# A change to a kernel

A Trainium2 kernel in Tile for eight cores. Each change is traced through the code before it is run; then its result is given, and at the end why.

## The inputs

From the reference program:

~~~python
kernel_name = 'mk_decoder_preln_d1_seqx_r4_133749'
~~~

The reference program's inputs, by name, type and shape, before any split over the cores:

~~~text
x: bfloat16 [8, 256, 512]
ctx_2048: bfloat16 [8, 256, 512]
L0_attn_Wq: bfloat16 [512, 2048]
L0_attn_Wk: bfloat16 [512, 512]
L0_attn_Wv: bfloat16 [512, 512]
L0_attn_Wo: bfloat16 [2048, 512]
L0_attn_bo: bfloat16 [512]
L0_xattn_ssm_kernel: bfloat16 [32, 512]
L0_xattn_D: bfloat16 [32]
L0_ffn_w_gate_up: bfloat16 [4096, 512]
L0_ffn_w_proj: bfloat16 [512, 2048]
~~~

## The kernel

This version passes the check below.

~~~python
import math
import ml_dtypes
import numpy as np
import concourse.bass as bass
import concourse.tile as tile
from concourse import mybir
from concourse.kernels.custom_comms.mesh import tile_mesh_allgather_device
F32 = mybir.dt.float32
BF = mybir.dt.bfloat16
I16 = mybir.dt.int16
ALU = mybir.AluOpType
ACTF = mybir.ActivationFunctionType
AX = mybir.AxisListType
GROUPS = [list(range(8))]
NTZ = 3
def input_shard_spec():
    eight = ("core_a", "core_b", "hbm")
    return {
        "x": (eight, None, None),
        "ctx_2048": (eight, None, None),
        "L0_ffn_w_gate_up": (eight, None),
        "L0_ffn_w_proj": (None, eight),
    }
def _consts():
    bf = ml_dtypes.bfloat16
    d = np.arange(128) % 64
    inv = 1.0 / 10000.0 ** ((d // 2 * 2) / 64.0)
    ang = inv[:, None] * np.arange(256)[None, :]
    cs = np.stack([np.cos(ang), np.cos(ang), np.sin(ang), np.sin(ang)], 1)
    rot = np.zeros((128, 128), np.float32)
    for i in range(64):
        rot[2 * i + 1, 2 * i] = -1.0
        rot[2 * i, 2 * i + 1] = 1.0
    ident = np.eye(128, dtype=np.float32)
    pt_ = np.zeros((128, 128), np.float32)
    pw_ = np.zeros((128, 128), np.float32)
    for i in range(128):
        pt_[i, i % 8 * 16 + i // 8] = 1.0
        pw_[i, i % 64 * 2 + i // 64] = 1.0
    mats = np.concatenate([rot, ident, pt_, pw_], 1).astype(bf)
    slope = 2.0 ** (-(np.arange(1, 33) * 8.0 / 32))
    pos = np.arange(256.0)
    def split(v):
        hi = v.astype(np.float32).astype(bf)
        lo = (v - hi.astype(np.float64)).astype(np.float32).astype(bf)
        return hi, lo
    qa = np.zeros((4, 32, 256), bf)
    ka = np.zeros((4, 8, 256), bf)
    sh, sl = split(slope)
    bh, bl = split(-slope[:, None] * pos[None, :])
    qa[0], qa[1] = sh[:, None], sl[:, None]
    qa[2], qa[3] = bh, bl
    ka[0] = ka[1] = pos.astype(bf)[None, :]
    ka[2] = ka[3] = np.ones(256, bf)
    return cs.astype(bf), mats, qa, ka
def kernel(tc: tile.TileContext, ins: dict, outs: list) -> None:
    nc = tc.nc
    cs_np, rot_np, qa_np, ka_np = _consts()
    cs_d = nc.inline_tensor(cs_np, name="c_cs")
    rot_d = nc.inline_tensor(rot_np, name="c_rot")
    qa_d = nc.inline_tensor(qa_np, name="c_qa")
    ka_d = nc.inline_tensor(ka_np, name="c_ka")
    x, ctx = ins["x"], ins["ctx_2048"]
    Wq, Wk, Wv, Wo, bo = (ins["L0_attn_" + n] for n in ("Wq", "Wk", "Wv", "Wo", "bo"))
    ker, Dv = ins["L0_xattn_ssm_kernel"], ins["L0_xattn_D"]
    wgu, wpr = ins["L0_ffn_w_gate_up"], ins["L0_ffn_w_proj"]
    out = outs[0]
    V, S, G, T, Y = nc.vector, nc.scalar, nc.gpsimd, nc.tensor, nc.sync
    kpad_d = nc.dram_tensor("kpad", [32, 640], BF)
    with (
        tc.sbuf_pool(name="st", bufs=1) as P1,
        tc.sbuf_pool(name="tmp", bufs=2) as P2,
        tc.psum_pool(name="pj", bufs=2) as PJ,
        tc.psum_pool(name="sc", bufs=2) as SC,
        tc.psum_pool(name="cx", bufs=2) as CX,
    ):
        def t1(shape, dt, name, tag=None):
            return P1.tile(shape, dt, name=name, tag=tag or name)
        def load(tile_ap, src):
            Y.dma_start(out=tile_ap, in_=src)
        xs = t1([128, 2, 512], BF, "xs")
        load(xs[:], x[0].rearrange("(b p) d -> p b d", p=128))
        gun = t1([128, 4, 512], BF, "gun", "f2")
        load(gun[:], wgu.rearrange("(b p) d -> p b d", p=128))
        mats = t1([128, 512], BF, "mats")
        S.dma_start(out=mats[:], in_=rot_d[:, :])
        rot, idb, ptok, pwt = (mats[:, k * 128:(k + 1) * 128] for k in range(4))
        wk = t1([128, 4, 512], BF, "wk", "f0")
        load(wk[:], Wk.rearrange("(b p) c -> p b c", p=128))
        wpn = t1([128, 4, 256], BF, "wpn", "h0")
        load(wpn[:], wpr.rearrange("(b p) h -> p b h", p=128))
        cs = t1([128, 4, 256], BF, "cs", "h3")
        load(cs[:], cs_d[:, :, :])
        cos2, sin2 = cs[:, 0:2, :], cs[:, 2:4, :]
        wqv = Wq.rearrange("(b p) c -> p b c", p=128)
        wq = [t1([128, 4, 512], BF, f"wq{c}", f"w{c}") for c in range(4)]
        qr = t1([68, 32, 256], BF, "qr", "big1")
        kr = t1([68, 8, 256], BF, "kr")
        load(wq[0][:], wqv[:, :, 0:512])
        S.dma_start(out=qr[64:68], in_=qa_d[:, :, :])
        S.dma_start(out=kr[64:68], in_=ka_d[:, :, :])
        kp = t1([32, 640], BF, "kp")
        dsb = t1([32, 1], BF, "dsb")
        S.dma_start(out=kp[:, 128:640], in_=ker[:, :])
        S.dma_start(out=dsb[:], in_=Dv.rearrange("(p o) -> p o", o=1))
        wv = t1([128, 4, 512], BF, "wv", "f1")
        load(wv[:], Wv.rearrange("(b p) c -> p b c", p=128))
        load(wq[1][:], wqv[:, :, 512:1024])
        cxn = t1([128, 2, 512], BF, "cxn", "h1")
        load(cxn[:], ctx[0].rearrange("(b p) d -> p b d", p=128))
        bob = t1([1, 512], BF, "bob")
        S.dma_start(out=bob[:], in_=bo.rearrange("(o c) -> o c", o=1))
        for c in range(2, 4):
            load(wq[c][:], wqv[:, :, c * 512:(c + 1) * 512])
        neg30 = t1([128, 1], F32, "neg30")
        V.memset(neg30[:], -30.0)
        mhalf = t1([128, 1], F32, "mhalf")
        V.memset(mhalf[:], -0.5)
        o2048 = t1([128, 1], BF, "o2048")
        V.memset(o2048[:], 1.0 / 2048)
        v1 = t1([128, 2, 8, 65], BF, "v1")
        G.memset(v1[:, :, :, 64:65], 1.0)
        ones1 = t1([1, 128], BF, "ones1")
        G.memset(ones1[:], 1.0)
        G.memset(kp[:, 0:128], 0.0)
        def layernorm(src, dst, flat=None):
            bs = P2.tile([128, 6], F32, name="bs")
            V.bn_stats(out=bs[:], in_=src if flat is None else flat)
            mv = P2.tile([128, 2], F32, name="mv")
            V.bn_aggr(out=mv[:], in_=bs[:])
            ve = P2.tile([128, 1], F32, name="ve")
            V.tensor_scalar(out=ve[:], in0=mv[:, 1:2], scalar1=1e-5, scalar2=None, op0=ALU.add)
            rs = P2.tile([128, 1], F32, name="rs")
            G.tensor_tensor(out=rs[:], in0=ve[:], in1=mhalf[:, 0:1], op=ALU.pow)
            V.tensor_scalar(out=dst, in0=src, scalar1=mv[:, 0:1], scalar2=rs[:], op0=ALU.subtract, op1=ALU.mult)
        def cxtile(shape, dt, name):
            return CX.tile(shape, dt, name=name, tag="cx")
        xnT = t1([128, 4, 256], BF, "xnT")
        for b in range(2):
            xn = P2.tile([128, 512], BF, name="xn")
            layernorm(xs[:, b], xn[:])
            pt = PJ.tile([128, 4, 128], BF, name="pt", tag="pj")
            for d in range(4):
                T.transpose(out=pt[:, d], in_=xn[:, d * 128:(d + 1) * 128], identity=idb)
            (V.tensor_copy if b else S.copy)(out=xnT[:, :, b * 128:(b + 1) * 128], in_=pt[:])
        def rope(ps, dst_even, dst_odd):
            qb = P2.tile([128, 2, 256], BF, name="qb", bufs=3)
            S.copy(out=qb[:], in_=ps[:])
            pr = PJ.tile([128, 2, 256], F32, name="pr", tag="pj")
            T.matmul(out=pr[:], lhsT=rot, rhs=qb[:], start=True, stop=True)
            ta = P2.tile([128, 2, 256], BF, name="ta", bufs=3)
            G.tensor_tensor(out=ta[:], in0=qb[:], in1=cos2, op=ALU.mult)
            tb = P2.tile([128, 2, 256], BF, name="tb")
            V.tensor_tensor(out=tb[:], in0=pr[:], in1=sin2, op=ALU.mult)
            V.tensor_tensor(out=dst_even, in0=ta[0:64], in1=tb[0:64], op=ALU.add)
            V.tensor_tensor(out=dst_odd, in0=ta[64:128], in1=tb[64:128], op=ALU.add)
        krv = kr[0:64].rearrange("p (b t) s -> p t b s", t=2)
        for half in range(2):
            pk = PJ.tile([128, 2, 256], F32, name="pk", tag="pj")
            for j in range(2):
                blk = half * 2 + j
                for d in range(4):
                    T.matmul(out=pk[:, j], lhsT=wk[:, d, blk * 128:(blk + 1) * 128], rhs=xnT[:, d], start=(d == 0), stop=(d == 3))
            rope(pk, krv[:, 0, half * 2:half * 2 + 2], krv[:, 1, half * 2:half * 2 + 2])
        def vproj(b):
            pv = PJ.tile([128, 8, 64], F32, name="pv", tag="pj")
            for d in range(4):
                T.matmul(out=pv[:], lhsT=xnT[:, d, b * 128:(b + 1) * 128], rhs=wv[:, d], start=(d == 0), stop=(d == 3))
            S.copy(out=v1[:, b, :, 0:64], in_=pv[:])
        qrv = qr[0:64].rearrange("p (b t) s -> p t b s", t=2)
        ctxT = t1([128, 16, 2, 128], BF, "ctxT")
        rden = t1([128, 2, 32], F32, "rden")
        def qproj(g):
            pq = PJ.tile([128, 2, 256], F32, name="pq", tag="pj")
            for j in range(2):
                blk = g * 2 + j
                for d in range(4):
                    T.matmul(out=pq[:, j], lhsT=wq[blk // 4][:, d, blk % 4 * 128:(blk % 4 + 1) * 128], rhs=xnT[:, d], start=(d == 0), stop=(d == 3))
            rope(pq, qrv[:, 0, g * 2:g * 2 + 2], qrv[:, 1, g * 2:g * 2 + 2])
        def attn(g, sb):
            nt = sb + 1
            s_ = slice(sb * 128, sb * 128 + 128)
            ps = SC.tile([128, 2, 4, 128], F32, name="ps", tag="sc")
            for tb in range(nt):
                T.matmul(out=ps[:, tb], lhsT=kr[:, g, tb * 128:(tb + 1) * 128], rhs=qr[:, 4 * g:4 * g + 4, s_], start=True, stop=True)
            S.activation(out=ps[:, 0:nt], in_=ps[:, 0:nt], func=ACTF.Tanh, scale=1.0 / 240)
            pT = P2.tile([128, 2, 4, 128], BF, name="pT", bufs=2)
            S.activation(out=pT[:, 0:nt], in_=ps[:, 0:nt], func=ACTF.Exp, scale=30.0, bias=neg30[:])
            G.affine_select(out=pT[:, sb], in_=pT[:, sb], pattern=[[0, 4], [1, 128]], compare_op=ALU.is_ge, fill=0.0, base=0, channel_multiplier=-1)
            pc = cxtile([128, 4, 65], F32, "pc")
            for h in range(4):
                for tb in range(nt):
                    T.matmul(out=pc[:, h], lhsT=pT[:, tb, h], rhs=v1[:, tb, g], start=(tb == 0), stop=(tb == nt - 1))
            rd = rden[:, sb, 4 * g:4 * g + 4]
            V.reciprocal(out=rd, in_=pc[:, :, 64])
            cn = P2.tile([128, 256], BF, name="cn")
            V.tensor_tensor(
                out=cn[:].rearrange("p (h e) -> p h e", h=4),
                in0=pc[:, :, 0:64], in1=rd.unsqueeze(2).to_broadcast([128, 4, 64]), op=ALU.mult)
            px = cxtile([128, 2, 128], BF, "px")
            for j in range(2):
                T.transpose(out=px[:, j], in_=cn[:, j * 128:(j + 1) * 128], identity=ptok)
            (V.tensor_copy if sb else S.copy)(out=ctxT[:, 2 * g:2 * g + 2, sb], in_=px[:])
        mine = t1([128, 3072], BF, "mine")
        qz = t1([128, 2, 24, 64, 2], BF, "qz", "kvmk")
        mk, sg = qz[:, 0], qz[:, 1]
        wsc = t1([128, 2, 48], BF, "wsc")
        wblocks = [(gun[:, b], 4 * b, 4) for b in range(4)] + [(wpn[:, 2 * b:2 * b + 2].rearrange("p b h -> p (b h)"), 16 + 4 * b, 4) for b in range(2)]
        def quant_in():
            for src, k0, n in wblocks:
                sv = src.rearrange("p (k g e) -> p k g e", g=2, e=64)
                S.activation(out=mk[:, k0:k0 + n].rearrange("p k e g -> p k g e"), in_=sv, func=ACTF.Abs)
                S.activation(out=sg[:, k0:k0 + n].rearrange("p k e g -> p k g e"), in_=sv, func=ACTF.Sign)
        def quant_sum():
            pa = cxtile([128, 48], F32, "pabs")
            for e in range(64):
                T.matmul(out=pa[:], lhsT=idb, rhs=mk[:, :, e], start=(e == 0), stop=(e == 63))
            V.tensor_scalar(out=wsc[:, 0], in0=pa[:], scalar1=1.0 / 64, scalar2=1e-8, op0=ALU.mult, op1=ALU.max)
            V.tensor_scalar(out=wsc[:, 1], in0=wsc[:, 0], scalar1=0.5, scalar2=None, op0=ALU.mult)
        def quant_blocks(k0):
            def sc_(i):
                return wsc[:, i, 2 * k0:2 * k0 + 8].rearrange("p (k o g) -> p k o g", o=1, g=2).to_broadcast([128, 4, 64, 2])
            m_, s_ = mk[:, k0:k0 + 4], sg[:, k0:k0 + 4]
            V.tensor_tensor(out=m_, in0=m_, in1=sc_(1), op=ALU.is_gt)
            V.tensor_tensor(out=s_, in0=s_, in1=sc_(0), op=ALU.mult)
            V.tensor_tensor(out=s_, in0=s_, in1=m_, op=ALU.mult)
        sgf = sg.rearrange("p k e g -> p k (e g)")
        mg = mine[:, 0:2048].rearrange("p (d r) -> p d r", d=4)
        mw = mine[:, 2048:3072].rearrange("p (k d) -> p k d", k=2)
        every = t1([128, 8, 3072], BF, "every")
        def quant_t(dst, k, k0, n, ident):
            px = cxtile([128, 4, 128], BF, "pxq")
            for b in range(4):
                T.transpose(out=px[:, b], in_=sgf[:, k0 + b * n + k], identity=ident)
            (S.copy if k % 2 else V.tensor_copy)(out=dst[:, k].rearrange("p (b r) -> p b r", b=4), in_=px[:])
        V.tensor_tensor(out=kp[:, 128:129], in0=kp[:, 128:129], in1=dsb[:], op=ALU.add)
        Y.dma_start(out=kpad_d[:, :], in_=kp[:])
        cT = t1([128, 4, 16, 32], BF, "cT")
        kv = t1([128, 4, 5, 8, 32], BF, "kv")
        Wc = t1([128, 4, 40, 32], BF, "Wc")
        tzs = {}
        def tload(c):
            tz = P2.tile([128, 4, 512], BF, name="tz", bufs=NTZ)
            load(tz[:], bass.AP(kpad_d, c * 4 * 640 + 1, [[1, 128], [640, 4], [1, 512]]))
            tzs[c] = tz
        def convprep():
            for b in range(2):
                px = cxtile([128, 4, 128], BF, "pxc")
                cxr = P2.tile([128, 4, 128], BF, name="cxr", tag="xn")
                src = cxn[:, b]
                G.tensor_copy(out=cxr[:], in_=bass.AP(src.tensor, src.offset + 127, [list(src.ap[0]), [128, 4], [-1, 128]]))
                for d in range(4):
                    T.transpose(out=px[:, d], in_=cxr[:, d], identity=idb)
                V.tensor_copy(out=cT[:, :, 0:8, b * 16:(b + 1) * 16], in_=px[:].rearrange("p d (h i) -> p d i h", i=8))
            V.tensor_copy(out=cT[:, :, 8:16], in_=cT[:, :, 0:8])
            for dl in range(5):
                (V if dl < 2 else G).tensor_tensor(out=kv[:, :, dl], in0=cT[:, :, 0:8], in1=cT[:, :, dl:dl + 8], op=ALU.mult)
        def conv(c):
            tz = tzs[c]
            for h2 in range(2):
                pcv = PJ.tile([128, 2, 4, 40], F32, name="pcv", tag="pj")
                h0 = c * 4 + h2 * 2
                for h in range(2):
                    for lag in range(4):
                        T.matmul(out=pcv[:, h, lag:4], lhsT=tz[:, h2 * 2 + h, lag * 128:(lag + 1) * 128], rhs=kv[:, 0:4 - lag, :, :, h0 + h].rearrange("p b e i -> p b (e i)"), start=(lag == 0), stop=(lag == 3))
                V.tensor_copy(out=Wc[:, :, :, h0:h0 + 2].rearrange("p b e h -> p h b e"), in_=pcv[:])
        wov = Wo.rearrange("(b p) c -> p b c", p=128)
        wo = []
        def wload(c):
            w = t1([128, 4, 512], BF, f"wo{c}", f"w{c}")
            load(w[:], wov[:, c * 4:(c + 1) * 4])
            wo.append(w)
        for c in range(NTZ):
            tload(c)
        quant_in()
        for g in range(8):
            qproj(g)
            if g == 0:
                vproj(0)
            attn(g, 0)
            if g == 0:
                quant_sum()
            if g == 1:
                vproj(1)
            if 1 <= g < 5:
                quant_blocks(4 * (g - 1))
            if g in (5, 6):
                quant_blocks(4 * g - 4)
                quant_t(mg, 2 * g - 10, 0, 4, pwt)
                quant_t(mg, 2 * g - 9, 0, 4, pwt)
        for k in range(2):
            quant_t(mw, k, 16, 2, idb)
        for c in range(4):
            wload(c)
        tile_mesh_allgather_device(tc, every[:, :, 0:2048], mine[:, 0:2048], "R p f -> S p R f", replica_groups=GROUPS)
        for c in range(NTZ, 8):
            tload(c)
        convprep()
        for g in range(8):
            attn(g, 1)
            conv(g)
        tile_mesh_allgather_device(tc, every[:, :, 2048:3072], mine[:, 2048:3072], "R p f -> S p R f", replica_groups=GROUPS)
        x2s, xfT = [], []
        def tail(sb):
            po = PJ.tile([128, 512], F32, name="po", tag="pj")
            T.matmul(out=po[:], lhsT=ones1[:], rhs=bob[:], start=True, stop=False)
            T.matmul(out=po[:], lhsT=ptok, rhs=xs[:, sb], start=False, stop=False)
            for blk in range(16):
                T.matmul(out=po[:], lhsT=ctxT[:, blk, sb], rhs=wo[blk // 4][:, blk % 4], start=False, stop=(blk == 15))
            xn = P2.tile([128, 512], BF, name="xn")
            layernorm(po[:], xn[:])
            pt = cxtile([128, 4, 128], BF, "ptq")
            for d in range(4):
                T.transpose(out=pt[:, d], in_=xn[:, d * 128:(d + 1) * 128], identity=idb)
            qn = t1([128, 4, 16, 16], BF, f"qn_{sb}")
            ptv = pt[:].rearrange("p d (i h) -> p d i h", i=8)
            V.tensor_copy(out=qn[:, :, 0:8], in_=ptv)
            S.copy(out=qn[:, :, 8:16], in_=ptv)
            hs_ = slice(sb * 16, sb * 16 + 16)
            prods = [(0, 0), (1, 1), (1, 0), (2, 1), (2, 0), (3, 1), (3, 0), (4, 1)]
            for k, (dl, fwd) in enumerate(prods):
                M = P2.tile([128, 4, 8, 16], BF, name="M", tag="ta", bufs=3)
                c0 = dl * 8
                if dl == 0 or fwd:
                    V.tensor_tensor(out=M[:], in0=Wc[:, :, c0:c0 + 8, hs_], in1=qn[:, :, dl:dl + 8], op=ALU.mult)
                else:
                    V.tensor_tensor(out=M[:, :, dl:8], in0=Wc[:, :, c0:c0 + 8 - dl, hs_], in1=qn[:, :, 0:8 - dl], op=ALU.mult)
                    V.tensor_tensor(out=M[:, :, 0:dl], in0=Wc[:, :, c0 + 8 - dl:c0 + 8, hs_], in1=qn[:, :, 8 - dl:8], op=ALU.mult)
                for lb in range(4):
                    T.matmul(out=po[:, lb * 128:(lb + 1) * 128], lhsT=M[:, lb].rearrange("p j h -> p (j h)"), rhs=idb, start=False, stop=(k == 7 and lb == 3), skip_group_check=True)
            xf = P2.tile([128, 512], BF, name="xf", tag="xn")
            layernorm(po[:].rearrange("p (k g e) -> p k g e", g=2, e=64), xf[:].rearrange("p (k e g) -> p k g e", g=2, e=64), po[:])
            x2 = t1([128, 512], F32, f"x2_{sb}", f"h{2 * sb + 1}")
            S.copy(out=x2[:], in_=po[:])
            pf = cxtile([128, 4, 128], BF, "ptf")
            for d in range(4):
                T.transpose(out=pf[:, d], in_=xf[:, d * 128:(d + 1) * 128], identity=idb)
            xT = t1([128, 4, 128], BF, f"xT_{sb}")
            S.copy(out=xT[:], in_=pf[:])
            x2s.append(x2)
            xfT.append(xT)
        eg = every[:, :, 0:2048].rearrange("p r (d c) -> p r d c", d=4)
        ep = every[:, :, 2048:3072].rearrange("p r (k d) -> p r k d", k=2)
        osb = t1([128, 2, 512], BF, "osb")
        def ffn(sb):
            hT = t1([128, 16, 128], BF, f"hT_{sb}", f"f{2 * sb}")
            hq = t1([128, 16, 128], BF, f"hq_{sb}", f"f{2 * sb + 1}")
            for q in range(4):
                pg = SC.tile([128, 2, 4, 128], F32, name="pg", tag="sc")
                for half in range(2):
                    for c in range(4):
                        for d in range(4):
                            T.matmul(out=pg[:, half, c], lhsT=eg[:, half * 4 + q, d, c * 128:(c + 1) * 128], rhs=xfT[sb][:, d], start=(d == 0), stop=(d == 3))
                sg_ = P2.tile([128, 4, 128], BF, name="sg_", tag="qb", bufs=3)
                S.activation(out=sg_[:], in_=pg[:, 0], func=ACTF.Silu)
                V.tensor_tensor(out=hT[:, 4 * q:4 * q + 4], in0=sg_[:], in1=pg[:, 1], op=ALU.mult)
                S.activation(out=hq[:, 4 * q:4 * q + 4], in_=hT[:, 4 * q:4 * q + 4], func=ACTF.Square)
            pf = PJ.tile([128, 512], F32, name="pf", tag="pj")
            for j in range(16):
                T.matmul(out=pf[:], lhsT=hT[:, j], rhs=ep[:, j // 2, j % 2], start=(j == 0), stop=(j == 15))
            pss = cxtile([128, 1], F32, "pss")
            for j in range(16):
                T.matmul(out=pss[:], lhsT=hq[:, j], rhs=o2048[:], start=(j == 0), stop=(j == 15))
            e1 = P2.tile([128, 1], F32, name="e1")
            V.tensor_scalar(out=e1[:], in0=pss[:], scalar1=float(np.finfo(np.float32).eps), scalar2=None, op0=ALU.add)
            iv = P2.tile([128, 1], F32, name="iv")
            G.tensor_tensor(out=iv[:], in0=e1[:], in1=mhalf[:, 0:1], op=ALU.pow)
            V.scalar_tensor_tensor(out=osb[:, sb], in0=pf[:], scalar=iv[:], in1=x2s[sb][:], op0=ALU.mult, op1=ALU.add)
        tail(0)
        tail(1)
        ffn(0)
        ffn(1)
        allo = t1([128, 8, 1024], BF, "allo", "big1")
        tile_mesh_allgather_device(tc, allo[:], osb[:].rearrange("p b d -> p (b d)"), "R p f -> S p R f", replica_groups=GROUPS)
        alv = allo[:].rearrange("p r (b d) -> p r b d", b=2)
        outv = out.rearrange("r (b h j) d -> j h r b d", b=2, j=8)
        for j in range(8):
            for b in range(2):
                Y.dma_start(out=outv[j, :, :, b], in_=alv[j * 16:(j + 1) * 16, :, b])
~~~

## The check

Each version is built for the chip and then run in the instruction-level simulator with its race detector on. The run must end, and the outputs must be finite and agree with the reference within bounds. A version can fail by a data race, a semaphore race, a deadlock, NaN or inf, wrong values, a read of memory that it has not written, or a refusal by the build. The simulator fills memory that was never written with NaN and refuses most reads of bytes that still belong to an earlier tile. Tile gives a tile its slot at its first write; tiles of one tag take their slots in the order in which the code first writes them, while other ready work may be reordered; a deadlock over slots is found when the kernel is built.

## Change 1, to the kernel above

~~~diff
--- before.py
+++ after.py
@@ -3,7 +3,7 @@
 import numpy as np
 import concourse.bass as bass
 import concourse.tile as tile
-from concourse import mybir
+from concourse import libnrt, mybir
 from concourse.kernels.custom_comms.mesh import tile_mesh_allgather_device
 F32 = mybir.dt.float32
 BF = mybir.dt.bfloat16
@@ -12,7 +12,7 @@
 ACTF = mybir.ActivationFunctionType
 AX = mybir.AxisListType
 GROUPS = [list(range(8))]
-NTZ = 3
+NTZ = 4
 def input_shard_spec():
     eight = ("core_a", "core_b", "hbm")
     return {
@@ -83,7 +83,7 @@
         gun = t1([128, 4, 512], BF, "gun", "f2")
         load(gun[:], wgu.rearrange("(b p) d -> p b d", p=128))
         mats = t1([128, 512], BF, "mats")
-        S.dma_start(out=mats[:], in_=rot_d[:, :])
+        load(mats[:], rot_d[:, :])
         rot, idb, ptok, pwt = (mats[:, k * 128:(k + 1) * 128] for k in range(4))
         wk = t1([128, 4, 512], BF, "wk", "f0")
         load(wk[:], Wk.rearrange("(b p) c -> p b c", p=128))
@@ -97,19 +97,19 @@
         qr = t1([68, 32, 256], BF, "qr", "big1")
         kr = t1([68, 8, 256], BF, "kr")
         load(wq[0][:], wqv[:, :, 0:512])
-        S.dma_start(out=qr[64:68], in_=qa_d[:, :, :])
-        S.dma_start(out=kr[64:68], in_=ka_d[:, :, :])
+        G.dma_start(out=qr[64:68], in_=qa_d[:, :, :])
+        G.dma_start(out=kr[64:68], in_=ka_d[:, :, :])
         kp = t1([32, 640], BF, "kp")
         dsb = t1([32, 1], BF, "dsb")
-        S.dma_start(out=kp[:, 128:640], in_=ker[:, :])
-        S.dma_start(out=dsb[:], in_=Dv.rearrange("(p o) -> p o", o=1))
+        G.dma_start(out=kp[:, 128:640], in_=ker[:, :])
+        G.dma_start(out=dsb[:], in_=Dv.rearrange("(p o) -> p o", o=1))
         wv = t1([128, 4, 512], BF, "wv", "f1")
         load(wv[:], Wv.rearrange("(b p) c -> p b c", p=128))
         load(wq[1][:], wqv[:, :, 512:1024])
         cxn = t1([128, 2, 512], BF, "cxn", "h1")
         load(cxn[:], ctx[0].rearrange("(b p) d -> p b d", p=128))
         bob = t1([1, 512], BF, "bob")
-        S.dma_start(out=bob[:], in_=bo.rearrange("(o c) -> o c", o=1))
+        G.dma_start(out=bob[:], in_=bo.rearrange("(o c) -> o c", o=1))
         for c in range(2, 4):
             load(wq[c][:], wqv[:, :, c * 512:(c + 1) * 512])
         neg30 = t1([128, 1], F32, "neg30")
@@ -135,6 +135,11 @@
             V.tensor_scalar(out=dst, in0=src, scalar1=mv[:, 0:1], scalar2=rs[:], op0=ALU.subtract, op1=ALU.mult)
         def cxtile(shape, dt, name):
             return CX.tile(shape, dt, name=name, tag="cx")
+        warm = t1([128, 512], BF, "warm", "h2")
+        V.memset(warm[:], 0.0)
+        pw = PJ.tile([128, 512], F32, name="pw", tag="pj")
+        for k in range(14):
+            T.matmul(out=pw[:], lhsT=warm[:, 0:128], rhs=warm[:], start=True, stop=True)
         xnT = t1([128, 4, 256], BF, "xnT")
         for b in range(2):
             xn = P2.tile([128, 512], BF, name="xn")
@@ -206,17 +211,18 @@
         mk, sg = qz[:, 0], qz[:, 1]
         wsc = t1([128, 2, 48], BF, "wsc")
         wblocks = [(gun[:, b], 4 * b, 4) for b in range(4)] + [(wpn[:, 2 * b:2 * b + 2].rearrange("p b h -> p (b h)"), 16 + 4 * b, 4) for b in range(2)]
-        def quant_in():
-            for src, k0, n in wblocks:
+        def quant_in(blks):
+            for src, k0, n in blks:
                 sv = src.rearrange("p (k g e) -> p k g e", g=2, e=64)
                 S.activation(out=mk[:, k0:k0 + n].rearrange("p k e g -> p k g e"), in_=sv, func=ACTF.Abs)
                 S.activation(out=sg[:, k0:k0 + n].rearrange("p k e g -> p k g e"), in_=sv, func=ACTF.Sign)
-        def quant_sum():
-            pa = cxtile([128, 48], F32, "pabs")
+        def quant_sum(k0, n):
+            pa = cxtile([128, 32], F32, "pabs")
             for e in range(64):
-                T.matmul(out=pa[:], lhsT=idb, rhs=mk[:, :, e], start=(e == 0), stop=(e == 63))
-            V.tensor_scalar(out=wsc[:, 0], in0=pa[:], scalar1=1.0 / 64, scalar2=1e-8, op0=ALU.mult, op1=ALU.max)
-            V.tensor_scalar(out=wsc[:, 1], in0=wsc[:, 0], scalar1=0.5, scalar2=None, op0=ALU.mult)
+                T.matmul(out=pa[:, 0:2 * n], lhsT=idb, rhs=mk[:, k0:k0 + n, e], start=(e == 0), stop=(e == 63))
+            c_ = slice(2 * k0, 2 * k0 + 2 * n)
+            V.tensor_scalar(out=wsc[:, 0, c_], in0=pa[:, 0:2 * n], scalar1=1.0 / 64, scalar2=1e-8, op0=ALU.mult, op1=ALU.max)
+            V.tensor_scalar(out=wsc[:, 1, c_], in0=wsc[:, 0, c_], scalar1=0.5, scalar2=None, op0=ALU.mult)
         def quant_blocks(k0):
             def sc_(i):
                 return wsc[:, i, 2 * k0:2 * k0 + 8].rearrange("p (k o g) -> p k o g", o=1, g=2).to_broadcast([128, 4, 64, 2])
@@ -228,11 +234,12 @@
         mg = mine[:, 0:2048].rearrange("p (d r) -> p d r", d=4)
         mw = mine[:, 2048:3072].rearrange("p (k d) -> p k d", k=2)
         every = t1([128, 8, 3072], BF, "every")
-        def quant_t(dst, k, k0, n, ident):
-            px = cxtile([128, 4, 128], BF, "pxq")
-            for b in range(4):
-                T.transpose(out=px[:, b], in_=sgf[:, k0 + b * n + k], identity=ident)
-            (S.copy if k % 2 else V.tensor_copy)(out=dst[:, k].rearrange("p (b r) -> p b r", b=4), in_=px[:])
+        def quant_t(dst, nk, k0, ident):
+            px = SC.tile([128, 4, 4, 128], BF, name="pxq", tag="sc")
+            for k in range(nk):
+                for b in range(4):
+                    T.transpose(out=px[:, k, b], in_=sgf[:, k0 + b * nk + k], identity=ident)
+                (S.copy if k % 2 else V.tensor_copy)(out=dst[:, k].rearrange("p (b r) -> p b r", b=4), in_=px[:, k])
         V.tensor_tensor(out=kp[:, 128:129], in0=kp[:, 128:129], in1=dsb[:], op=ALU.add)
         Y.dma_start(out=kpad_d[:, :], in_=kp[:])
         cT = t1([128, 4, 16, 32], BF, "cT")
@@ -251,10 +258,13 @@
                 G.tensor_copy(out=cxr[:], in_=bass.AP(src.tensor, src.offset + 127, [list(src.ap[0]), [128, 4], [-1, 128]]))
                 for d in range(4):
                     T.transpose(out=px[:, d], in_=cxr[:, d], identity=idb)
-                V.tensor_copy(out=cT[:, :, 0:8, b * 16:(b + 1) * 16], in_=px[:].rearrange("p d (h i) -> p d i h", i=8))
-            V.tensor_copy(out=cT[:, :, 8:16], in_=cT[:, :, 0:8])
-            for dl in range(5):
-                (V if dl < 2 else G).tensor_tensor(out=kv[:, :, dl], in0=cT[:, :, 0:8], in1=cT[:, :, dl:dl + 8], op=ALU.mult)
+                pxv = px[:].rearrange("p d (h i) -> p d i h", i=8)
+                V.tensor_copy(out=cT[:, :, 0:8, b * 16:(b + 1) * 16], in_=pxv)
+                S.copy(out=cT[:, :, 8:16, b * 16:(b + 1) * 16], in_=pxv)
+        def kvprod(dl, eng, parts):
+            n = 4 // parts
+            for k in range(parts):
+                eng.tensor_tensor(out=kv[:, k * n:(k + 1) * n, dl], in0=cT[:, k * n:(k + 1) * n, 0:8], in1=cT[:, k * n:(k + 1) * n, dl:dl + 8], op=ALU.mult)
         def conv(c):
             tz = tzs[c]
             for h2 in range(2):
@@ -272,33 +282,43 @@
             wo.append(w)
         for c in range(NTZ):
             tload(c)
-        quant_in()
+        quant_in(wblocks[:4])
         for g in range(8):
             qproj(g)
             if g == 0:
                 vproj(0)
+                quant_sum(0, 16)
             attn(g, 0)
             if g == 0:
-                quant_sum()
+                for k0 in range(0, 16, 4):
+                    quant_blocks(k0)
+                quant_t(mg, 4, 0, pwt)
+                tile_mesh_allgather_device(tc, every[:, :, 0:2048], mine[:, 0:2048], "R p f -> S p R f", replica_groups=GROUPS)
+                quant_in(wblocks[4:])
             if g == 1:
                 vproj(1)
-            if 1 <= g < 5:
-                quant_blocks(4 * (g - 1))
-            if g in (5, 6):
-                quant_blocks(4 * g - 4)
-                quant_t(mg, 2 * g - 10, 0, 4, pwt)
-                quant_t(mg, 2 * g - 9, 0, 4, pwt)
-        for k in range(2):
-            quant_t(mw, k, 16, 2, idb)
+                convprep()
+            if g == 2:
+                quant_sum(16, 8)
+                kvprod(0, V, 2)
+                kvprod(1, G, 4)
+            if g == 3:
+                quant_blocks(16)
+                quant_blocks(20)
+                kvprod(2, V, 2)
+            if g == 4:
+                quant_t(mw, 2, 16, idb)
+                kvprod(3, G, 4)
+                kvprod(4, V, 2)
         for c in range(4):
             wload(c)
-        tile_mesh_allgather_device(tc, every[:, :, 0:2048], mine[:, 0:2048], "R p f -> S p R f", replica_groups=GROUPS)
         for c in range(NTZ, 8):
             tload(c)
-        convprep()
+        order = {0: (0, 1), 1: (2, 3), 2: (4,), 3: (5,), 4: (6,), 5: (7,)}
         for g in range(8):
             attn(g, 1)
-            conv(g)
+            for c in order.get(g, ()):
+                conv(c)
         tile_mesh_allgather_device(tc, every[:, :, 2048:3072], mine[:, 2048:3072], "R p f -> S p R f", replica_groups=GROUPS)
         x2s, xfT = [], []
         def tail(sb):
@@ -368,12 +388,26 @@
             V.scalar_tensor_tensor(out=osb[:, sb], in0=pf[:], scalar=iv[:], in1=x2s[sb][:], op0=ALU.mult, op1=ALU.add)
         tail(0)
         tail(1)
+        allo = t1([128, 8, 2, 512], BF, "allo", "big1")
+        outv = out.rearrange("r (b h j) d -> b j h r d", b=2, j=8)
+        def send(sb):
+            with tc.collective(replica_groups=GROUPS, shared_outs=[allo[:]], sems=1) as cc:
+                (recv,) = cc.sems
+                for arm in tc.SwitchCoreId([mybir.EngineType.Pool], n=256):
+                    rank = arm.logical % 8
+                    base = arm.logical - rank
+                    phys = [libnrt.logical_to_physical_core_id(base + r, arm.node_id_4, trn_type="TRN2") for r in range(8)]
+                    masks = [libnrt.get_dma_mask_from_physical(phys[r], phys[0]) for r in range(8)]
+                    if rank == 0:
+                        cc.wait_entry_barrier(synchronizes=[allo[:]])
+                        G.tensor_copy(out=allo[:, 0, sb], in_=osb[:, sb])
+                        cc.wait_inc(recv, sum(bin(m).count("1") for m in masks[1:]), acquire=[allo[:]])
+                    else:
+                        pa = libnrt.PhysicalAddress.from_phys(phys[0], node_id=arm.node_id_4)
+                        cc.remote_dma(allo[:, rank, sb], osb[:, sb], remote_sem=recv, pid=pa.pnc, routing_id=pa.rid, dma_engine_mask=masks[rank])
+            for j in range(8):
+                (Y if j % 2 else S).dma_start(out=outv[sb, j], in_=allo[j * 16:(j + 1) * 16, :, sb])
         ffn(0)
+        send(0)
         ffn(1)
-        allo = t1([128, 8, 1024], BF, "allo", "big1")
-        tile_mesh_allgather_device(tc, allo[:], osb[:].rearrange("p b d -> p (b d)"), "R p f -> S p R f", replica_groups=GROUPS)
-        alv = allo[:].rearrange("p r (b d) -> p r b d", b=2)
-        outv = out.rearrange("r (b h j) d -> j h r b d", b=2, j=8)
-        for j in range(8):
-            for b in range(2):
-                Y.dma_start(out=outv[j, :, :, b], in_=alv[j * 16:(j + 1) * 16, :, b])
+        send(1)
~~~

### Trace

**Step 1. Hunks in order.**
- Import of `libnrt`; `NTZ` 3 to 4, which adds a slot to tag `tz`.
- `mats` loads on Y; `qr[64:68]`, `kr[64:68]`, `kp[:,128:640]`, `dsb`, `bob` load on G.
- New tile `warm` (tag `h2`) and 14 matmuls into `pw` (tag `pj`).
- `quant_in(blks)`; `quant_sum(k0, n)` with `pa` `[128, 32]`.
- `quant_t` moves to tag `sc` with a `[128,4,4,128]` tile.
- `convprep` writes both halves of `cT` from PSUM; `kvprod` splits the `kv` products.
- The main loop is reordered: the first all-gather goes to g=0, the second half of quantization to g=0..4, convs to g=0..5.
- `allo` is `[128,8,2,512]`; `send(sb)` replaces the last all-gather; output DMAs run per `sb` on Y and S.

**Step 2. Space.** Growth is 4096 bytes for `tz` and 1024 for `h2`. Bytes per partition:
- `xs` 2048, `mats` 1024, `f0`..`f3` 16384, `h0`, `h1`, `h3` 6144, `w0`..`w3` 16384, `big1` 16384, `kr` 4096, `kp` 1280: 63744.
- `bob` 1024, `v1` 2080, `ones1` 256, `xnT` 2048, `ctxT` 8192, `rden` 256, `mine` 6144, `kvmk` 12288, `wsc` 192: 96224.
- `every` 49152, `cT` 4096, `kv` 10240, `Wc` 10240, `qn` 4096, `xT` 2048, `osb` 2048: 178144.
- `P2`: `xn` 2048, `qb` 3072, `ta` 3072, `tb` 2048, `pT` 4096, `cn` 1024, `tz` 16384: 209888.
- `h2` 1024 and about 512 for small tiles at 32 bytes each: 211424.

The Trainium skill's SBUF page gives about 208 KiB usable. The printed tiles fit with about 1,400 bytes left. Anything the all-gather helper allocates is not printed.

**Step 3. PSUM.** `pj` is 2 × 1 bank and `cx` 2 × 1. `ps` is 2·4·128·4 = 4096 bytes, two banks, so `sc` takes four; the total is eight. The new `pxq` is 4·4·128·2 = 4096 bytes, the same size. Each transpose output is 256 contiguous bytes inside one bank, so every pair fills an aligned word, and transposes do not accumulate. PE writing k=1 while V copies k=0 touches one bank, but Tile serializes a same-bank pair of engines within a tensor.

**Step 4. Warm matmuls.** Is `warm` written first? `V.memset(warm[:], 0.0)` covers all 512 columns. The output is 512 fp32, one bank, `start=True` each time, and nothing reads `pw`. Its slot frees after the fourteenth matmul, and `pt` follows in tag order.

**Step 5. Moved loads.** All five G loads keep the dtype and do plain copies, legal from GpSimd. `kp[:, 0:128]` is still memset by G on disjoint columns, and the add of `dsb` follows through tracked dependencies.

**Step 6. Quantization indices.** `quant_in(wblocks[:4])` writes k 0..15. `quant_sum(0, 16)` reads `mk[:, 0:16, e]`, 32 columns, into `pa[:, 0:32]`, then fills `wsc` columns 0..31. `quant_blocks(0,4,8,12)` reads columns up to 31, and comes after in the code. `quant_in(wblocks[4:])` writes k 16..23; at g=2 `quant_sum(16, 8)` writes `pa[:, 0:16]` and `wsc` 32..47; `quant_blocks(16)` and `(20)` read exactly those at g=3. The sum reads `mk` before the blocks overwrite it in place, for both halves. The matmul group runs e=0 start to e=63 stop over the same 2n columns.

For `quant_t(mg, 4, 0, pwt)` the source is `sgf[:, b*4 + k]`, the old index `k0 + b*n + k` with n=4. For `mw`, `16 + b*2 + k`, also the old one. All of `mine[:, 0:2048]` is written before the first all-gather, and 2048:3072 at g=4 before the second.

**Step 7. Conv operands.** `convprep` at g=1 writes `cT[:, :, 0:8]` by V and `8:16` by S from the same `pxv`, equal to the former copy. V and S reading one bank would collide if unordered, but the tracker orders them. `kvprod`: with parts 2, rows 0:2 and 2:4; with parts 4, single rows. dl 0 and 1 come at g=2, 2 at g=3, 3 and 4 at g=4, so all of `kv` exists before `conv(0)`. The largest slice is `cT[..., 4:12]`, inside 16.

`order` gives convs 0,1 / 2,3 / 4 / 5 / 6 / 7, each once. `Wc` is complete before `tail`.

**Step 8. Slot cycles.** `tload` 0..3 take four slots; 4..7 wait for conv 0..3, whose inputs do not depend on anything behind those loads on Y. `wload(c)` needs `w{c}` released by the `qproj` calls, already earlier. `cxr` takes tag `xn` after the two layernorm tiles are consumed. `allo` takes `big1` after the last `qr` reader, `attn(7, 1)`. No cycle appears. The early all-gather sits at the same place on every core, so no core waits on one that skips it.

**Step 9. The send counts.** Rank 0 waits for `sum(bin(m).count("1") for m in masks[1:])` on `recv`; each sender r uses `masks[rank]`, computed with the same arguments. Seven sends add exactly that sum if an engine posts one increment, as the DMA page describes completion. Each `with tc.collective` asks for its own `sems=1`. Destinations `allo[:, rank, sb]` are disjoint over rank and sb, so send(1) does not hit bytes being read out for sb 0.

**Step 10. Are the remote writes ordered after the release of `qr` on rank 0?** Only the rank 0 arm calls `cc.wait_entry_barrier(synchronizes=[allo[:]])`; the sender arm goes straight to `cc.remote_dma`. The printed lines show no wait there. `shared_outs=[allo[:]]` names the destination to the collective, but whether `remote_dma` carries the readiness wait lies in lines left out, and the Trainium skill does not say. This stays open as a possible race. Data dependency offers some distance: senders need `ffn(0)`, which needs both gathers, and rank 0's second gather comes after its `attn(7, 1)` in the code, though the wait of a peer does not prove that release.

**Step 11. Ranks 1..7 read `allo`.** The output loop stands outside the switch, so `allo[j * 16:(j + 1) * 16, :, sb]` is read on every core, while only rank 0 receives. On the others the bytes are old `qr` on partitions 0..67 and unwritten on 68..127. The Tile program records the collective as the writer of `allo`, so the build sees a written tile. Whether the simulator objects on those cores, and whether their `out` is compared, is not decided by the printed lines. It is the strongest suspicion, with G as its form.

**Step 12. Output indexing.** `outv` is `b j h r d`; `outv[sb, j]` is `[16, 8, 512]`, and `allo[j*16:(j+1)*16, :, sb]` is `[16, 8, 512]`. The former code used the same h, r, d order. Rank 0 fills `allo[:, 0, sb]` itself by `G.tensor_copy`, SBUF to SBUF.

**Step 13. Weighing.** The compute reordering closes everywhere. Two places remain: unreceived `allo` on ranks 1..7, then the missing visible barrier in the sender arm. Both turn on unprinted lines; the gather to rank 0 alone is coherent if only core 0's output counts. The riskiest new access is the output DMA from `allo`, closed on rank 0 by `cc.wait_inc(recv, ..., acquire=[allo[:]])`. The forecast is a pass, with a read of stale or unwritten data as the likeliest failure.

Verdict before the run: it passes the check (chance of passing: 59 in 100).

### Result

The version read memory that it had not written, or went out of bounds.

~~~text
concourse.bass_interp.WorkerFailure: Worker process crashed during simulation: 2 (exit code 1), 5 (exit code 1)
Worker 2 raised RuntimeError: Attempt to read data for sbuf tensor allo_1385 (id: 168) accessed memory that's potentially conflicting with
- qr_125 (line 78, id: 16)
(The other workers' errors are in this exception's `raised`, and on stderr.)
~~~

## Trying a fix

Step 11 found this fault: worker 2, a sender, read `allo_1385` where `qr_125` bytes still lay, through the output loop after the switch. Every core writes `out`, so each needs all eight slices of `allo[:, :, sb]`; a per-`sb` all-gather supplies them and keeps the early transfer.

~~~diff
--- before.py
+++ after.py
@@ -392,18 +392,5 @@
         outv = out.rearrange("r (b h j) d -> b j h r d", b=2, j=8)
         def send(sb):
-            with tc.collective(replica_groups=GROUPS, shared_outs=[allo[:]], sems=1) as cc:
-                (recv,) = cc.sems
-                for arm in tc.SwitchCoreId([mybir.EngineType.Pool], n=256):
-                    rank = arm.logical % 8
-                    base = arm.logical - rank
-                    phys = [libnrt.logical_to_physical_core_id(base + r, arm.node_id_4, trn_type="TRN2") for r in range(8)]
-                    masks = [libnrt.get_dma_mask_from_physical(phys[r], phys[0]) for r in range(8)]
-                    if rank == 0:
-                        cc.wait_entry_barrier(synchronizes=[allo[:]])
-                        G.tensor_copy(out=allo[:, 0, sb], in_=osb[:, sb])
-                        cc.wait_inc(recv, sum(bin(m).count("1") for m in masks[1:]), acquire=[allo[:]])
-                    else:
-                        pa = libnrt.PhysicalAddress.from_phys(phys[0], node_id=arm.node_id_4)
-                        cc.remote_dma(allo[:, rank, sb], osb[:, sb], remote_sem=recv, pid=pa.pnc, routing_id=pa.rid, dma_engine_mask=masks[rank])
+            tile_mesh_allgather_device(tc, allo[:, :, sb], osb[:, sb], "R p f -> S p R f", replica_groups=GROUPS)
             for j in range(8):
                 (Y if j % 2 else S).dma_start(out=outv[sb, j], in_=allo[j * 16:(j + 1) * 16, :, sb])
~~~

Each gather fills `[128, 8, 512]` of `allo` on every core before the loop reads that half, and the two halves are disjoint. The helper already takes strided destinations of this form in `every`. No printed tile grows. A pass is likely; the main risks are how the helper handles two gathers into `allo` with reads between them, and a numeric or ordering fault elsewhere that the stopped simulation hid. Chance of passing: 85 in 100.

The patched version passed the check.

The run confirms that a gather on all eight cores removes the refused read; the patched version was not run on a chip. It cures the fault but gives up the gather to core 0 alone, and leaves `libnrt` imported without use. "each needs all eight slices" goes too far: each core must have written what it reads, while no printed line says that `out` counts on cores 1 to 7. The helper's inner order is not printed.

## Why change 1 failed

The stated check refuses most reads of bytes that still belong to an earlier tile, and it refused this one. No wait helps cores 1 to 7: the join pads their count up to the largest over the arms, so the wait is met without data. Before the change, an all-gather filled `allo` on all eight cores.

On a chip, cores 1 to 7 would store stale `qr` data to `out`. Whether that spoils the result depends on whether `out` is shared or compared there, which nothing printed settles (not run).

The trace in hindsight. Step 11 reached the very read, then let it go: "Whether the simulator objects on those cores, and whether their `out` is compared, is not decided by the printed lines." The first half was decided by the check as stated, since step 11 itself had found "old `qr`" on partitions 0..67. Whether `out` is compared does not matter to a refused read. Step 13 then made the pass hang on "if only core 0's output counts" and closed the riskiest access "on rank 0" alone, though seven cores run the same loop without any write.

Step 10's open question about the sender arm was not the reported fault. The patched version has no such arm, so its pass does not settle that question. The byte sum in step 2 recounts correctly to 211424.

To carry over. When an all-gather is replaced by sends to one core, check for each arm of the core switch that the bytes read later on that core are written there, by the core itself or by a peer. A read after the join runs on all cores, so it is sound only if that holds in every arm; otherwise keep the read inside the arms that receive.
